# A change to a kernel

A Trainium2 kernel in Tile for eight cores. Each change is traced through the code before it is run; then its result is given, and at the end why.

## The inputs

From the reference program:

~~~python
kernel_name = 'mk_seq_preln_d2_jaxref_r8_1abd85'
~~~

The reference program's inputs, by name, type and shape, before any split over the cores:

~~~text
L0_attn_z: bfloat16 [2, 1024, 128]
L0_attn_wq: bfloat16 [128, 64]
L0_attn_wk: bfloat16 [128, 64]
L0_attn_wv: bfloat16 [128, 64]
L0_attn_fcq_w: bfloat16 [64, 1024]
L0_attn_fcq_b: bfloat16 [1024]
L0_attn_fck_w: bfloat16 [64, 1024]
L0_attn_fck_b: bfloat16 [1024]
L0_attn_fcv_w: bfloat16 [64, 1024]
L0_attn_fcv_b: bfloat16 [1024]
L0_attn_fco_w: bfloat16 [1024, 128]
L0_attn_fco_b: bfloat16 [128]
L0_ffn_router_w: bfloat16 [8, 128]
L0_ffn_up_proj: bfloat16 [8, 128, 256]
L0_ffn_down_proj: bfloat16 [8, 128, 128]
L1_attn_W_kv_down: bfloat16 [128, 128]
L1_attn_W_k_up: bfloat16 [128, 128]
L1_attn_W_v_up: bfloat16 [128, 128]
L1_attn_W_q: bfloat16 [128, 128]
L1_attn_W_q_rope: bfloat16 [128, 32]
L1_attn_W_k_rope: bfloat16 [128, 32]
L1_attn_W_o: bfloat16 [128, 128]
L1_ffn_Wr1: bfloat16 [128, 32]
L1_ffn_br1: bfloat16 [32]
L1_ffn_Wr2: bfloat16 [32, 8]
L1_ffn_br2: bfloat16 [8]
L1_ffn_Ws1: bfloat16 [128, 512]
L1_ffn_bs1: bfloat16 [512]
L1_ffn_Ws2: bfloat16 [512, 128]
L1_ffn_bs2: bfloat16 [128]
L1_ffn_We1: bfloat16 [8, 128, 512]
L1_ffn_be1: bfloat16 [8, 512]
L1_ffn_We2: bfloat16 [8, 512, 128]
L1_ffn_be2: bfloat16 [8, 128]
~~~

## The kernel

This version passes the check below. Parts that the changes do not touch are left out, as marked.

~~~python
import math
import ml_dtypes
import numpy as np
import concourse.bass as bass
import concourse.tile as tile
from concourse import mybir
F32 = mybir.dt.float32
BF = mybir.dt.bfloat16
U32 = mybir.dt.uint32
AF = mybir.ActivationFunctionType
ALU = mybir.AluOpType
AX = mybir.AxisListType
EPS = 1e-5
GROUP = [list(range(8))]
LO, HI = 1e-25, 1e25
def input_shard_spec():
    return {"L0_attn_z": ("core_a", None, None)}
def _tables():
    tab = np.zeros((4, 128, 544), np.float32)
    inv = 1.0 / 10000.0 ** (np.arange(0, 32, 2, dtype=np.float32) / 32)
    p = np.arange(128)
    for c in range(4):
# ... lines 23 to 27 left out
        key = 4 * (p % 32) + p // 32
        qry = 4 * np.arange(32) + c
        tab[c, :, 512:544] = np.where(key[:, None] <= qry[None, :], 0.0, -1e30)
    const = np.zeros((128, 128 + 8), np.float32)
    const[:, :128] = np.eye(128)
    const[:, 128:136] = np.arange(8)
    bfc = np.zeros((64, 1024), np.float32)
    rows = np.arange(64)
    m8 = (rows[:, None] // 8 == np.arange(8)[None, :]).astype(np.float32)
    bfc[:64, 0:1024] = np.repeat(m8, 128, axis=1)
    idn = np.zeros((128, 128 + 1024), np.float32)
    idn[:, :128] = np.eye(128)
    idn[:8, 128:] = np.repeat(np.eye(8), 128, axis=1)
    k = np.arange(512)
    ktok = 4 * (32 * (k // 128) + k % 32) + k % 128 // 32
    nat = np.where(ktok[None, None, :] <= (4 * p[None, :] + np.arange(4)[:, None])[:, :, None], 0.0, -1e30)
    return tab, const, bfc.astype(ml_dtypes.bfloat16), idn.astype(ml_dtypes.bfloat16), nat.astype(ml_dtypes.bfloat16)
def kernel(tc: tile.TileContext, ins: dict, outs: list) -> None:
# ... lines 46 to 61 left out
    ):
        def mtile(dt=F32, name="m"):
            return P.tile([128, 512 if dt == F32 else 1024], dt, name=name, tag="m", bufs=2)
        def stile(name="s"):
            return P.tile([128, 2, 512], F32, name=name, tag="S", bufs=2)
        def atile(name="acc"):
            return P.tile([128, 512], F32, name=name, tag="A", bufs=2)
        def load(name, shape, src, eng, dt=BF):
            t = W.tile(shape, dt, name=name)
            eng.dma_start(out=t[:], in_=src)
            return t
# ... lines 73 to 79 left out
        rows = W.tile([16, 128], BF, name="rows")
# ... lines 81 to 89 left out
        rhs1 = W.tile([128, 352], BF, name="rhs1")
# ... lines 91 to 98 left out
        qw = W.tile([128, 224], BF, name="qw")
# ... lines 100 to 103 left out
        tab = W.tile([128, 544], F32, name="tab")
# ... lines 105 to 108 left out
        wr2b = W.tile([33, 8], BF, name="wr2b")
# ... lines 110 to 113 left out
        we1 = W.tile([128, 9, 512], BF, name="we1")
        we2 = W.tile([128, 9, 4, 128], BF, name="we2")
        b2 = W.tile([128, 128], BF, name="b2")
        idb = idn[:]
        hm8 = bfc[:].rearrange("p (h q) -> p h q", h=8)
        idf = const[:, 0:128]
        iota8 = const[:, 128:136]
        E = {}
        safe = False
        mhalf = W.tile([128, 8], F32, name="mhalf")
        zva = W.tile([128, 8, 65], BF, name="zva")
        fcvT = W.tile([128, 8, 128], BF, name="fcvT")
        xo = W.tile([128, 2, 128], BF, name="xo")
        st = W.tile([128, 10, 6], F32, name="st")
        mv = W.tile([128, 10, 2], F32, name="mv")
        rstd = W.tile([128, 10], F32, name="rstd")
        zn = W.tile([128, 10, 128], BF, name="zn")
        zT = W.tile([128, 10, 128], BF, name="zT")
        wT = W.tile([64, 2, 128], BF, name="wT")
        keff = W.tile([128, 8, 128], BF, name="keff")
        qeff = W.tile([128, 8, 128], BF, name="qeff")
        bT = W.tile([128, 16], BF, name="bT")
        MX = [qeff, keff]
        qh = [W.tile([128, 8, 128], BF, name=f"qh{i}") for i in range(2)]
        Q2 = [W.tile([128, 16, 128], BF, name=f"q2_{i}") for i in range(2)]
        one = W.tile([128, 1], F32, name="one")
        def root(sl):
            n = sl.stop - sl.start
            nc.vector.tensor_scalar(out=rstd[:, sl], in0=mv[:, sl, 1], scalar1=EPS, scalar2=None, op0=ALU.add)
            return gp.tensor_tensor(out=rstd[:, sl], in0=rstd[:, sl], in1=mhalf[:, 0:n], op=ALU.pow)
        def stats(sl, src):
            for s in range(sl.start, sl.stop):
                nc.vector.bn_stats(out=st[:, s, :], in_=src(s))
        def aggr(sl):
            for s in range(sl.start, sl.stop):
                nc.vector.bn_aggr(out=mv[:, s, :], in_=st[:, s, :])
        def norm(sl, src):
            for s in range(sl.start, sl.stop):
                nc.vector.tensor_scalar(out=zn[:, s, :], in0=src(s), scalar1=mv[:, s, 0:1], scalar2=rstd[:, s:s + 1],
                                        op0=ALU.subtract, op1=ALU.mult)
        def own(s):
            return xo[:, s, :]
        def tok(s):
            return xa[:, s - 2, :]
        def qh_half(i, a, copy):
            ps = mtile()
            nc.tensor.matmul(ps[:], lhsT=rows[0:8, :], rhs=sel8[:, 512 * a:512 * a + 512], start=True, stop=False, skip_group_check=True)
            for k in range(4):
                nc.tensor.matmul(ps[:, 128 * k:128 * k + 128], lhsT=qeff[:, 4 * a + k, :], rhs=zT[:, i, :], start=False, stop=True,
                                 skip_group_check=True)
            copy(qh[i][:, 4 * a:4 * a + 4, :].rearrange("p j q -> p (j q)"), ps[:])
        def q2_half(i, a, copy):
            pe, po = mtile(), mtile()
            for k in range(4):
                j = 4 * a + k
                for o, p_ in ((0, pe), (64, po)):
                    nc.tensor.matmul(p_[:, 128 * k:128 * k + 128], lhsT=keff[o:o + 64, j, :], rhs=qh[i][o:o + 64, j, :],
                                     start=True, stop=True)
            dst = Q2[i][:, 8 * a:8 * a + 8, :].rearrange("p (j o) q -> p o j q", o=2)
            copy(dst[:, 0], pe[:].rearrange("p (j q) -> p j q", j=4))
            nc.vector.tensor_copy(dst[:, 1], po[:].rearrange("p (j q) -> p j q", j=4))
        def qk0(i, g, t):
            s_ = stile()
            for b in range(2):
                nc.tensor.matmul(s_[:, b, :], lhsT=zT[:, 2 + t, :],
                                 rhs=Q2[i][:, 8 * g + 4 * b:8 * g + 4 * b + 4, :].rearrange("p h q -> p (h q)"),
                                 start=True, stop=not safe)
                if safe:
                    nc.tensor.matmul(s_[:, b, :], lhsT=E["neg1"],
                                     rhs=MX[g][0:16, 4 * b:4 * b + 4, :].rearrange("p h q -> p (h q)"), start=False, stop=True)
            return s_
        def block_max(mxn):
            mxb = wt("mxb", [128, 16], BF)
            nc.vector.tensor_copy(mxb[:], mxn[:])
            ps = mtile(BF)
            nc.tensor.transpose(ps[0:16, 0:128], mxb[:], idb)
            mxT = xa[0:16, 1, :]
            nc.vector.tensor_copy(mxT, ps[0:16, 0:128])
            for g in range(2):
                nc.vector.tensor_tensor(out=MX[g][0:16, :, :], in0=idb[0:16, 8 * g:8 * g + 8].unsqueeze(2).to_broadcast([16, 8, 128]),
                                        in1=mxT.unsqueeze(1).to_broadcast([16, 8, 128]), op=ALU.mult)
        def max0(i):
            mxn = wt("mxn", [128, 16])
            for h in range(16):
                s_ = stile()
                for b in range(2):
                    nc.tensor.matmul(s_[:, b, :], lhsT=Q2[i][:, h, :], rhs=zT[:, 2 + 4 * b:6 + 4 * b, :].rearrange("p t k -> p (t k)"),
                                     start=True, stop=True)
                nc.vector.tensor_reduce(out=mxn[:, h:h + 1], in_=s_[:].rearrange("p b c -> p (b c)"), op=ALU.max, axis=AX.X)
            block_max(mxn)
        def max1(i, parts):
            mxn = wt("mxn", [128, 16])
            n = len(parts)
            for h in range(16):
                s_ = stile()
                for b, (kt, diag, _) in enumerate(parts):
# ... lines 210 to 212 left out
                    if diag:
                        nc.tensor.matmul(s_[:, b, :], lhsT=idb, rhs=wrm[:], start=False, stop=True)
                nc.vector.tensor_reduce(out=mxn[:, h:h + 1], in_=s_[:, 0:n, :].rearrange("p b c -> p (b c)"), op=ALU.max, axis=AX.X)
            block_max(mxn)
        wrm = W.tile([128, 512], BF, name="wrm")
        def busy(n):
            ps = atile()
            for _ in range(n):
                nc.tensor.matmul(ps[:], lhsT=wrm[:, 0:128], rhs=wrm[:], start=True, stop=True)
        ET = mybir.EngineType
        with tc.manual_schedule(engines={ET.PE, ET.Activation, ET.DVE, ET.Pool}):
# ... lines 224 to 256 left out
            ps = P.tile([128, 1024], BF, name="ztp", tag="A", bufs=2)
# ... lines 258 to 264 left out
            ps = P.tile([128, 1024], BF, name="ztp", tag="A", bufs=2)
# ... lines 266 to 274 left out
        def values():
            ps = mtile()
            for s in range(8):
                nc.tensor.matmul(ps[:, 64 * s:64 * s + 64], lhsT=zT[:, 2 + s, :], rhs=wv[:], start=True, stop=True)
            nc.vector.tensor_copy(zva[:, :, 0:64], ps[:].rearrange("p (s c) -> p s c", s=8))
        PT = [W.tile([128, 4, 16, 128], BF, name=f"ptd{i}") for i in range(2)]
        PTF = PT[0]
        VA = [W.tile([128, 4, 16, 9], BF, name=f"va{i}") for i in range(2)]
        h1T = [W.tile([33, 128], F32, name=f"h1T{i}") for i in range(2)]
        snd = [W.tile([128, 384], BF, name=f"snd{i}") for i in range(2)]
        gwb = [W.tile([128, 128], BF, name=f"gwb{i}") for i in range(2)]
        gw = [W.tile([128, 8], F32, name=f"gw{i}") for i in range(2)]
        for i in range(2):
            E[f"qb{i}"] = W.tile([128, 16, 128], BF, name=f"qb{i}")
        def late_consts():
# ... lines 290 to 300 left out
            for e in range(9):
                gp.tensor_tensor(out=we1[:, e, :], in0=we1[:, e, :], in1=wb[:, e, :], op=ALU.subtract)
            sy.dma_start(out=we1[0:1, 0:8, :], in_=ins["L1_ffn_be1"].rearrange("(o e) i -> o e i", o=1))
            sy.dma_start(out=we1[0:1, 8, :], in_=ins["L1_ffn_bs1"][:].rearrange("(o i) -> o i", o=1))
            for t in range(1, 4):
                gp.memset(PT[1][:, t, :, 0:32 * t], 0.0)
        def pool_consts():
            gp.memset(fcvT[:], 0.0)
            gp.memset(b2[:], 0.0)
            for i in range(2):
# ... lines 311 to 313 left out
                gp.memset(h1T[i][32:33, :], 1.0)
                gp.memset(gwb[i][:], 0.0)
                gp.memset(gwb[i][:, 8:9], 1.0)
                gp.memset(wt(f"xnd{i}", [128, 128])[:, 0:1], 1.0)
            for t in range(1, 4):
                gp.memset(PT[0][:, t, :, 0:32 * t], 0.0)
        def late_prep():
            for w in (rhs1, qw):
                gp.tensor_copy(w[:, 160:192], w[:, 64:96])
                gp.tensor_scalar(out=w[:, 192:208], in0=w[:, 80:96], scalar1=-1.0, scalar2=None, op0=ALU.mult)
                gp.tensor_copy(w[:, 208:224], w[:, 64:80])
            xb = W.tile([128, 2, 128], F32, name="xb")
            gp.tensor_tensor(out=xb[:], in0=xo[:], in1=fcob[:].unsqueeze(1).to_broadcast([128, 2, 128]), op=ALU.add)
            wr1f = W.tile([128, 32], F32, name="wr1f")
            wr2f = W.tile([33, 8], F32, name="wr2f")
            mskb = W.tile([128, 32], BF, name="mskb")
            E["wr1f"], E["wr2f"], E["mskb"] = wr1f, wr2f, mskb
            gp.tensor_tensor(out=wr1f[:], in0=wr1b[:], in1=wr1c[:], op=ALU.subtract)
            gp.tensor_copy(wr1f[0:1, :], br1b[:])
            gp.tensor_copy(wr2f[:], wr2b[:])
# ... lines 334 to 338 left out
            wkdT = W.tile([128, 128], BF, name="wkdT")
            rw0T = W.tile([128, 8], F32, name="rw0T")
# ... lines 341 to 351 left out
            U = W.tile([128, 8, 128], BF, name="U")
# ... lines 353 to 355 left out
                for k in range(4):
                    j = 4 * g + k
                    nc.tensor.matmul(ps[:, 128 * k:128 * k + 128], lhsT=fcvT[:, j, :], rhs=fco[:, j, :], start=True, stop=True)
                nc.vector.tensor_copy(U[:, 4 * g:4 * g + 4, :].rearrange("p j c -> p (j c)"), ps[:])
                yield
            ps = mtile()
            for j in range(8):
                nc.tensor.matmul(ps[:, 0:128], lhsT=bT[:, 8 + j:9 + j].to_broadcast([128, 128]), rhs=fco[:, j, :], start=(j == 0), stop=(j == 7))
            xres = W.tile([128, 2, 128], F32, name="xres")
            E["xres"] = xres
            nc.vector.tensor_tensor(out=xres[:], in0=xb[:], in1=ps[:, 0:128].unsqueeze(1).to_broadcast([128, 2, 128]), op=ALU.add)
            yield
            ps = mtile()
            nc.tensor.matmul(ps[:, 0:352], lhsT=wkdT[:], rhs=rhs1[:], start=True, stop=True)
            kvw = W.tile([128, 352], BF, name="kvw")
            E["kvw"] = kvw
            nc.vector.tensor_copy(kvw[:], ps[:, 0:352])
            yield
        rec = W.tile([128, 2, 32], F32, name="rec")
        def wt(name, shape, dt=F32):
            if name not in E:
                E[name] = W.tile(shape, dt, name=name)
            return E[name]
        def exp0(s_, t):
            pt = K.tile([128, 8, 128], BF, name="pt", tag="pt", bufs=7)
            nc.scalar.activation(pt[:].rearrange("p h q -> p (h q)"), s_[:].rearrange("p b c -> p (b c)"), AF.Exp, scale=0.125)
            return pt
        def av0(i, g, t, pt, acc):
            for h in range(8):
                a, k = acc[h // 4], h % 4
                nc.tensor.matmul(a[:, 65 * k:65 * k + 65], lhsT=pt[:, h, :], rhs=zva[:, t, :],
                                 start=(t == 0 and k == 0), stop=(t == 7), skip_group_check=True)
        def end0(i, g, acc):
            ctxT = wt(f"ctxT{i}", [128, 8, 128], BF)
            cn = K.tile([128, 8, 64], BF, name="cn")
            for b in range(2):
                av = acc[b][:, 0:260].rearrange("p (h d) -> p h d", d=65)
                rc = rec[:, i, 8 * g + 4 * b:8 * g + 4 * b + 4]
                nc.vector.reciprocal(rc, av[:, :, 64])
                nc.vector.tensor_tensor(out=cn[:, 4 * b:4 * b + 4, :], in0=av[:, :, 0:64], in1=rc.unsqueeze(2).to_broadcast([128, 4, 64]), op=ALU.mult)
            yield
            tp = mtile(BF)
            for k in range(4):
                nc.tensor.transpose(tp[:, 128 * k:128 * k + 128], cn[:, 2 * k:2 * k + 2, :].rearrange("p h d -> p (h d)"), idb)
            nc.vector.tensor_copy(ctxT[:, 4 * g:4 * g + 4, :].rearrange("p j q -> p (j q)"), tp[:, 0:512])
            yield
            yield
        def layernorm(x, key, ptile):
            s6 = wt("s6" + key, [128, 6])
            m2 = wt("m2" + key, [128, 2])
            rs = wt("rs" + key, [128, 1])
            rs2 = wt("rs2" + key, [128, 1])
            xn = wt("xn" + key, [128, 128])
            nc.vector.bn_stats(out=s6[:], in_=x)
            nc.vector.bn_aggr(out=m2[:], in_=s6[:])
            nc.vector.tensor_scalar(out=rs[:], in0=m2[:, 1:2], scalar1=EPS, scalar2=None, op0=ALU.add)
            nc.gpsimd.tensor_tensor(out=rs2[:], in0=rs[:], in1=mhalf[:, 0:1], op=ALU.pow)
            lo = 1 if key[0] == "d" else 0
            nc.vector.tensor_scalar(out=xn[:, lo:128], in0=x[:, lo:128], scalar1=m2[:, 0:1], scalar2=rs2[:], op0=ALU.subtract, op1=ALU.mult)
            yield
            ps = ptile()
            nc.tensor.transpose(ps[:, 0:128], xn[:], idf)
            return ps
        def gates(key, ix, x, sc, g1):
            ixf = wt("ixf" + key, [128, 2])
            t = wt("t" + key, [128, 1])
            w2 = wt("w2" + key, [128, 2])
            g2 = wt("g2" + key, [128, 8])
            nc.scalar.activation(t[:], x[:], AF.Tanh, scale=sc)
            nc.vector.tensor_copy(ixf[:], ix[:, 0:2])
            nc.vector.tensor_scalar(out=w2[:, 0:1], in0=t[:], scalar1=1.0, scalar2=0.25, op0=ALU.add, op1=ALU.mult)
            nc.vector.tensor_scalar(out=w2[:, 1:2], in0=t[:], scalar1=-0.25, scalar2=0.25, op0=ALU.mult, op1=ALU.add)
            nc.vector.tensor_scalar(out=g1[:], in0=iota8, scalar1=ixf[:, 0:1], scalar2=w2[:, 0:1], op0=ALU.is_equal, op1=ALU.mult)
            nc.vector.tensor_scalar(out=g2[:], in0=iota8, scalar1=ixf[:, 1:2], scalar2=w2[:, 1:2], op0=ALU.is_equal, op1=ALU.mult)
            nc.vector.tensor_tensor(out=g1[:], in0=g1[:], in1=g2[:], op=ALU.add)
        def moe0(i):
            key = f"a{i}"
            ctxT = E[f"ctxT{i}"]
            ps = mtile()
            for j in range(8):
                nc.tensor.matmul(ps[:, 0:128], lhsT=ctxT[:, j, :], rhs=E["U"][:, j, :], start=(j == 0), stop=(j == 7))
            x1 = wt(f"x1_{i}", [128, 128])
            nc.vector.tensor_tensor(out=x1[:], in0=ps[:, 0:128], in1=E["xres"][:, i, :], op=ALU.add)
            ps = yield from layernorm(x1[:], key, mtile)
            xT = wt("xT" + key, [128, 128], BF)
            xTf = wt("xTf" + key, [128, 128])
            nc.vector.tensor_copy(xT[:], ps[:, 0:128])
            nc.vector.tensor_copy(xTf[:], ps[:, 0:128])
            yield
            lg = wt("lg" + key, [128, 8])
            mx = wt("mx" + key, [128, 8])
            ix = wt("ix" + key, [128, 8], U32)
            dd = wt("dd" + key, [128, 1])
            g1 = wt("g1" + key, [128, 8])
            def upmm(s_, g, off):
                for k in range(4):
                    nc.tensor.matmul(s_[:, 128 * k:128 * k + 128], lhsT=upw[:, 4 * g + k, off:off + 128], rhs=xT[:], start=True, stop=True)
            def silu(g, sg, su):
                th = wt(f"th{g}", [128, 512], BF)
                nc.scalar.activation(th[:], sg[:], AF.Tanh, scale=0.5)
                us = su
                if i == 1:
                    us = wt(f"us{g}", [128, 512], BF)
                    nc.scalar.copy(us[:], su[:])
                return th, us
            def product(g, th, sg, us):
                u = wt(f"u{g}", [128, 512], BF)
                nc.vector.scalar_tensor_tensor(out=u[:], in0=th[:], scalar=1.0, in1=sg[:], op0=ALU.add, op1=ALU.mult)
                hid = wt(f"hid{g}", [128, 512], BF)
                nc.vector.tensor_tensor(out=hid[:], in0=u[:], in1=us[:], op=ALU.mult)
                return hid
            ps = mtile()
            nc.tensor.matmul(ps[:, 0:8], lhsT=xTf[:], rhs=E["rw0T"][:], start=True, stop=True)
            nc.vector.tensor_copy(lg[:], ps[:, 0:8])
            sg = mtile()
            upmm(sg, 0, 0)
            yield
            su = mtile()
            upmm(su, 0, 128)
            th, us = silu(0, sg, su)
            nc.vector.max(out=mx[:], in_=lg[:])
            nc.vector.max_index(out=ix[:], in_max=mx[:], in_values=lg[:])
            nc.vector.tensor_tensor(out=dd[:], in0=mx[:, 0:1], in1=mx[:, 1:2], op=ALU.subtract)
            yield
            hids = [product(0, th, sg, us)]
            if i == 0:
                yield
                yield
            sg = mtile()
            upmm(sg, 1, 0)
            yield
            su = mtile()
            upmm(su, 1, 128)
            th, us = silu(1, sg, su)
            gates(key, ix, dd, 0.5, g1)
            yield
            hids.append(product(1, th, sg, us))
            yield
            if i == 0:
                yield
                yield
            x2 = wt(f"x2_{i}", [128, 128])
            x2b = wt(f"x2b_{i}", [128, 128])
            for g in range(2):
                ps = mtile()
                for k in range(4):
                    nc.tensor.matmul(ps[:, 128 * k:128 * k + 128], lhsT=hids[g][:, 128 * k:128 * k + 128],
                                     rhs=dnw[:, 4 * g + k, :], start=True, stop=True)
                for k in range(4):
                    ei = 4 * g + k
                    pk = ps[:, 128 * k:128 * k + 128]
                    if ei == 1:
                        nc.vector.tensor_scalar(out=x2b[:], in0=pk, scalar1=g1[:, 1:2], scalar2=None, op0=ALU.mult)
                        continue
                    dst = x2b if ei % 2 else x2
                    nc.vector.scalar_tensor_tensor(out=dst[:], in0=pk, scalar=g1[:, ei:ei + 1],
                                                   in1=(x1 if ei == 0 else dst)[:], op0=ALU.mult, op1=ALU.add)
                yield
            nc.vector.tensor_tensor(out=x2[:], in0=x2[:], in1=x2b[:], op=ALU.add)
        def qkv1(i):
            key = f"b{i}"
            ps = yield from layernorm(E[f"x2_{i}"][:], key, mtile)
            sd = snd[i]
            nc.vector.tensor_copy(sd[:, 256:384], ps[:, 0:128])
            xT = sd[:, 256:384]
            yield
            kvw = E["kvw"]
            pk, pq = mtile(), mtile()
            for p_, w in ((pk, kvw), (pq, qw)):
                nc.tensor.matmul(p_[0:96, 0:128], lhsT=w[:, 0:96], rhs=xT, start=True, stop=True)
                nc.tensor.matmul(p_[0:96, 128:256], lhsT=w[:, 96:192], rhs=xT, start=True, stop=True)
                nc.tensor.matmul(p_[64:96, 256:384], lhsT=w[:, 192:224], rhs=xT, start=True, stop=True)
            cs = tab[64:96, 128 * i:128 * i + 128]
            sn = tab[64:96, 256 + 128 * i:256 + 128 * i + 128]
            t1 = wt("t1" + key, [128, 2, 128])
            t2 = wt("t2" + key, [128, 2, 128])
            qn = wt("qn" + key, [64, 2, 128], BF)
            if i == 1:
                nc.scalar.copy(sd[0:64, 0:256], pk[0:64, 0:256])
            else:
                nc.vector.tensor_copy(sd[0:64, 0:256], pk[0:64, 0:256])
            for a, p_ in ((0, pk), (1, pq)):
                if a == 1:
                    (nc.scalar.copy if i == 1 else nc.vector.tensor_copy)(qn[:].rearrange("p a q -> p (a q)"), pq[0:64, 0:256])
                nc.vector.tensor_tensor(out=t1[64:96, a, :], in0=p_[64:96, 0:128], in1=cs, op=ALU.mult)
                nc.vector.tensor_tensor(out=t2[64:96, a, :], in0=p_[64:96, 256:384], in1=sn, op=ALU.mult)
                if a == 0:
                    nc.vector.tensor_tensor(out=sd[64:96, 0:256].rearrange("p (a q) -> p a q", a=2),
                                            in0=t1[64:96, 0:1, :].to_broadcast([32, 2, 128]),
                                            in1=t2[64:96, 0:1, :].to_broadcast([32, 2, 128]), op=ALU.add)
            ev = wt(f"ev{i}", [128, 8, 384], BF)
            with tc.collective(replica_groups=GROUP, shared_outs=[ev[:]], sems=1) as cc:
                cc.remote_dma_broadcast_einops(ev[:], sd[:], remote_sem=cc.sems[0], repeat="R p f -> S p R f")
                cc.wait_inc(cc.sems[0], 16, acquire=[ev[:]])
            Qb = wt(f"qb{i}", [128, 16, 128], BF)
            qr = wt("qr" + key, [128, 128], BF)
            nc.vector.tensor_tensor(out=qr[64:96], in0=t1[64:96, 1, :], in1=t2[64:96, 1, :], op=ALU.add)
            for a in range(2):
                nc.vector.tensor_tensor(out=Qb[0:64, 8 * a:8 * a + 8, :], in0=hm8,
                                        in1=qn[:, a:a + 1, :].to_broadcast([64, 8, 128]), op=ALU.mult)
                E[f"qdone{i}"] = nc.vector.tensor_copy(Qb[64:96, 8 * a:8 * a + 8, :], qr[64:96].unsqueeze(1).to_broadcast([32, 8, 128]))
            yield
        def recv1(i):
            kvw = E["kvw"]
            kg = wt(f"kg{i}", [128, 12, 128], BF)
            nc.vector.tensor_copy(kg[:].rearrange("p f (c r) -> p f c r", c=4),
                                  E[f"ev{i}"][:, bass.ds(bidx * 4, 4), :].rearrange("p c (f r) -> p f c r", r=32))
            ps = atile() if i == 0 else mtile()
            yield
            for t in range(4):
                nc.tensor.matmul(ps[:, 128 * t:128 * t + 128], lhsT=kg[:, 8 + t, :], rhs=kvw[:, 224:352], start=True, stop=True)
            E[f"va{i}"] = (nc.scalar.copy if i == 0 else nc.vector.tensor_copy)(VA[i][:, :, :, 0:8], ps[:].rearrange("p (t h d) -> p t h d", t=4, h=16))
            yield
        SC = 1.0 / math.sqrt(40.0)
        def chunks1(diag):
            for t in range(4):
                lo = 32 * t if diag else 0
                if 128 - lo > 64:
                    yield t, lo, 0, 8
                    yield t, lo, 8, 16
                else:
                    yield t, lo, 0, 16
# ... lines 578 to 594 left out
        def exp1(s_, PTt, t, lo, h0, h1):
            n = 128 - lo
            nh = (h1 - h0) // 2
            nc.scalar.activation(PTt[:, t, h0:h1, lo:128].rearrange("p (b h) q -> p b h q", b=2),
                                 s_[:, :, 0:nh * n].rearrange("p b (h q) -> p b h q", h=nh), AF.Exp, scale=SC)
        def av1(acc, PTt, V, t, h0, h1, first, last):
            for h in range(h0, h1):
                nc.tensor.matmul(acc[:, 9 * h:9 * h + 9], lhsT=PTt[:, t, h, :], rhs=V[:, t, h, :],
                                 start=(first and h == 0), stop=last, skip_group_check=True)
        def end1(i, acc):
            key = f"c{i}"
            av = acc[:, 0:144].rearrange("p (h d) -> p h d", d=9)
            rc = rec[:, i, 16:32]
            nc.vector.reciprocal(rc, av[:, :, 8])
            an = wt("an" + key, [128, 16, 8], BF)
            nc.vector.tensor_tensor(out=an[:], in0=av[:, :, 0:8], in1=rc.unsqueeze(2).to_broadcast([128, 16, 8]), op=ALU.mult)
            yield
            tp = acc[:, 256:320].bitcast(BF)
            nc.tensor.transpose(tp, an[:].rearrange("p h d -> p (h d)"), idb)
            aT = wt("aT" + key, [128, 128], BF)
            nc.vector.tensor_copy(aT[:], tp)
            yield
            nc.tensor.matmul(acc[:, 384:512], lhsT=aT[:], rhs=wo[:], start=True, stop=True)
            x3 = wt(f"x3_{i}", [128, 128])
            nc.vector.tensor_tensor(out=x3[:], in0=acc[:, 384:512], in1=E[f"x2_{i}"][:], op=ALU.add)
        def attn1(i, parts):
            seq = [(kt, dg, PTt) + c for kt, dg, PTt in parts for c in chunks1(dg)]
            if safe:
                max1(i, parts)
            acc = atile()
            n = len(seq)
            ss = {}
            def qk(k):
                if k < n:
                    kt, dg, PTt, t, lo, h0, h1 = seq[k]
                    ss[k] = qk1(i, kt, dg, t, lo, h0, h1)
            qk(0)
            qk(1)
            tl = seq[-1][3]
            def av(k):
                kt, dg, PTt, t, lo, h0, h1 = seq[k]
                av1(acc, PTt, VA[kt], t, h0, h1, k == 0, kt == parts[-1][0] and t == tl)
            for k in range(n):
                kt, dg, PTt, t, lo, h0, h1 = seq[k]
                exp1(ss.pop(k), PTt, t, lo, h0, h1)
                if k:
                    av(k - 1)
                qk(k + 2)
                yield
            av(n - 1)
            yield
            yield from end1(i, acc)
        def router1(i):
            key = f"d{i}"
            xT = wt("xT" + key, [128, 128], BF)
            ps = yield from layernorm(E[f"x3_{i}"][:], key, mtile)
            xTf = wt("xTf" + key, [128, 128])
            nc.vector.tensor_copy(xT[:], ps[:, 0:128])
            nc.vector.tensor_copy(xTf[:], ps[:, 0:128])
            yield
            ps = mtile()
            nc.tensor.matmul(ps[0:32, 0:128], lhsT=E["wr1f"][:], rhs=xTf[:], start=True, stop=True)
            nc.vector.tensor_scalar(out=h1T[i][0:32, :], in0=ps[0:32, 0:128], scalar1=0.0, scalar2=None, op0=ALU.max)
            yield
            nc.tensor.matmul(ps[:, 128:136], lhsT=h1T[i][:], rhs=E["wr2f"][:], start=True, stop=True)
            lg = wt("lg" + key, [128, 8])
            mx = wt("mx" + key, [128, 8])
            ix = wt("ix" + key, [128, 8], U32)
            tt = wt("tt" + key, [128, 8])
            ee = wt("ee" + key, [128, 2, 8])
            sm = wt("sm" + key, [128, 1])
            pd = wt("pd" + key, [128, 1])
            g1 = wt("g1" + key, [128, 8])
            nc.vector.tensor_copy(lg[:], ps[:, 128:136])
            nc.vector.max(out=mx[:], in_=lg[:])
            nc.vector.tensor_scalar(out=tt[:], in0=mx[:], scalar1=mx[:, 0:1], scalar2=None, op0=ALU.subtract)
            nc.scalar.activation(tt[:], tt[:], AF.Tanh, scale=0.5)
            nc.vector.max_index(out=ix[:], in_max=mx[:], in_values=lg[:])
            yield
            nc.vector.tensor_scalar(out=ee[:, 0, :], in0=tt[:], scalar1=1.0, scalar2=None, op0=ALU.add)
            nc.vector.tensor_scalar(out=ee[:, 1, :], in0=tt[:], scalar1=-1.0, scalar2=1.0, op0=ALU.mult, op1=ALU.add)
            nc.vector.reciprocal(ee[:, 1, :], ee[:, 1, :])
            nc.vector.tensor_tensor(out=ee[:, 0, :], in0=ee[:, 0, :], in1=ee[:, 1, :], op=ALU.mult)
            nc.vector.tensor_reduce(out=sm[:], in_=ee[:, 0, :], op=ALU.add, axis=AX.X)
            nc.vector.reciprocal(sm[:], sm[:])
            nc.vector.scalar_tensor_tensor(out=pd[:], in0=ee[:, 0, 0:1], scalar=ee[:, 0, 1:2], in1=sm[:], op0=ALU.subtract, op1=ALU.mult)
            gates(key, ix, pd, 0.25, g1)
            nc.vector.tensor_scalar(out=gw[i][:, 0:8], in0=g1[:], scalar1=2.0, scalar2=None, op0=ALU.mult)
            nc.vector.tensor_scalar(out=gwb[i][:, 0:8], in0=g1[:], scalar1=2.0, scalar2=None, op0=ALU.mult)
            yield
            ptr = ps[:, 256:320].bitcast(BF)
            nc.tensor.transpose(ptr, gwb[i][:], idb)
            gT = wt("gT" + key, [128, 128], BF)
            nc.vector.tensor_copy(gT[:], ptr)
            yield
        def experts1(i):
            key = f"d{i}"
            xT = E["xT" + key]
            pairs = [[0, 1], [2, 3], [4, 5], [6, 7], [8]]
            hid = {}
            def up(es):
                ne = len(es)
                s_ = stile()
                for b, e in enumerate(es):
                    for k in range(4):
                        nc.tensor.matmul(s_[:, b, 128 * k:128 * k + 128], lhsT=we1[:, e, 128 * k:128 * k + 128], rhs=xT[:],
                                         start=True, stop=True)
                hd = K.tile([128, 2, 4, 128], BF, name="hid1", tag="pt", bufs=7)
                nc.scalar.activation(hd[:, 0:ne].rearrange("p b k q -> p b (k q)"), s_[:, 0:ne, :], AF.Silu)
                for b, e in enumerate(es):
                    hid[e] = hd[:, b]
            y = wt("y" + key, [128, 128])
            y2 = wt("y2" + key, [128, 128])
            yb = wt(f"yb{i}", [128, 128], BF)
            def down(es):
                pd_ = atile()
                for j, e in enumerate(es):
                    for k in range(4):
                        nc.tensor.matmul(pd_[:, 128 * j:128 * j + 128], lhsT=hid[e][:, k, :], rhs=we2[:, e, k, :], start=(k == 0),
                                         stop=(k == 3 and e != 8), skip_group_check=True)
                    if e == 8:
                        nc.tensor.matmul(pd_[:, 128 * j:128 * j + 128], lhsT=E["gT" + key][:], rhs=b2[:], start=False, stop=True, skip_group_check=True)
                for j, e in enumerate(es):
                    pj = pd_[:, 128 * j:128 * j + 128]
                    g = None if e == 8 else gw[i][:, e:e + 1]
                    if e == 8:
                        nc.vector.tensor_tensor(out=yb[:], in0=pj, in1=y[:], op=ALU.add)
                    elif e == 1:
                        nc.vector.tensor_scalar(out=y2[:], in0=pj, scalar1=g, scalar2=None, op0=ALU.mult)
                    else:
                        dst = y2 if e % 2 else y
                        nc.vector.scalar_tensor_tensor(out=dst[:], in0=pj, scalar=g, in1=(E[f"x3_{i}"] if e == 0 else dst)[:],
                                                       op0=ALU.mult, op1=ALU.add)
                    if e == 7:
                        nc.vector.tensor_tensor(out=y[:], in0=y[:], in1=y2[:], op=ALU.add)
            for k in range(3):
                up(pairs[k])
                yield
            down([0, 1, 2, 3])
            yield
            up(pairs[3])
            yield
            up(pairs[4])
            yield
            down([4, 5, 6, 7])
            down([8])
            yield
            yg = W.tile([128, 8, 128], BF, name=f"yg{i}") if f"yg{i}" not in E else E[f"yg{i}"]
            E[f"yg{i}"] = yg
            with tc.collective(replica_groups=GROUP, shared_outs=[yg[:]], sems=1) as cc:
                cc.remote_dma_broadcast_einops(yg[:], yb[:], remote_sem=cc.sems[0], repeat="R p f -> S p R f")
                cc.wait_inc(cc.sems[0], 16, acquire=[yg[:]])
            ov = out.rearrange("b (i p c) d -> i p b c d", i=2, p=128, c=4)[i]
            nc.sync.dma_start(out=ov, in_=yg[:].rearrange("p (b c) d -> p b c d", b=2))
        def layer0():
            seq = [(i, g, t) for i in range(2) for g in range(2) for t in range(8)]
            n = len(seq)
            ss = {}
            def qk(k):
                if k < n:
                    ss[k] = qk0(*seq[k])
            ss[0], ss[1] = pre
            acc = None
            for k in range(n):
                i, g, t = seq[k]
                if t == 0:
                    acc = (atile(), atile())
                pt = exp0(ss.pop(k), t)
                qk(k + 2)
                if k == 0:
                    values()
                    qh_half(0, 1, nc.vector.tensor_copy)
                    q2_half(0, 1, nc.vector.tensor_copy)
                    late_consts()
                if k == 2:
                    for a in range(2):
                        qh_half(1, a, nc.vector.tensor_copy)
                        q2_half(1, a, nc.vector.tensor_copy)
                    run(late_prep())
                av0(i, g, t, pt, acc)
                if t == 7:
                    with tc.high_priority():
                        run(end0(i, g, acc))
                    if g == 1 and i == 0:
                        run(moe0(i))
                        run(qkv1(i))
        def run(g, n=None):
            while n is None or n > 0:
                if next(g, g) is g:
                    break
                n = None if n is None else n - 1
        def both(*gs):
            for g in gs:
                yield from g
        ext = W.tile([128, 4], F32, name="ext")
        allbad = W.tile([128, 8, 2], BF, name="allbad")
        flag = W.tile([128, 1], mybir.dt.int32, name="flag")
        def check():
            ones = W.tile([128, 128], BF, name="ones")
            okb = W.tile([128, 2], BF, name="okb")
            nbad = W.tile([128, 2], BF, name="nbad")
            gp.memset(ones[:], 1.0)
            allrec = rec[:].rearrange("p i h -> p (i h)")
            nc.vector.tensor_reduce(out=ext[:, 0:1], in_=allrec, op=ALU.max, axis=AX.X)
            nc.vector.tensor_reduce(out=ext[:, 1:2], in_=allrec, op=ALU.min, axis=AX.X)
            nc.vector.tensor_scalar(out=ext[:, 2:3], in0=ext[:, 0:1], scalar1=HI, scalar2=None, op0=ALU.is_le)
            nc.vector.tensor_scalar(out=ext[:, 3:4], in0=ext[:, 1:2], scalar1=LO, scalar2=None, op0=ALU.is_ge)
            nc.vector.tensor_tensor(out=okb[:, 0:1], in0=ext[:, 2:3], in1=ext[:, 3:4], op=ALU.mult)
            ps = mtile()
            nc.tensor.matmul(ps[:, 0:1], lhsT=ones[:], rhs=okb[:, 0:1], start=True, stop=True)
            nc.vector.tensor_scalar(out=nbad[:], in0=ps[:, 0:1].to_broadcast([128, 2]), scalar1=-1.0, scalar2=128.0, op0=ALU.mult, op1=ALU.add)
            with tc.collective(replica_groups=GROUP, shared_outs=[allbad[:]], sems=1) as cc:
                cc.remote_dma_broadcast_einops(allbad[:], nbad[:], remote_sem=cc.sems[0], repeat="R p f -> S p R f")
                cc.wait_inc(cc.sems[0], 16, acquire=[allbad[:]])
        layer0()
        A = attn1(0, [(0, True, PT[0])])
        M = both(moe0(1), qkv1(1))
        with tc.manual_schedule(engines={ET.DVE}):
            with tc.high_priority():
                run(M, 2)
            run(recv1(0))
            run(A, 7)
            with tc.high_priority():
                run(M)
        gens = {"x": A, "k": recv1(1), "r": router1(0), "a": attn1(1, [(0, False, PTF), (1, True, PT[1])]),
                "e": experts1(0), "t": router1(1), "f": experts1(1)}
        def merge(order):
            for g in order:
                if g == "c":
                    check()
                elif g.isupper():
                    run(gens[g.lower()])
                else:
                    run(gens[g], 1)
        with tc.manual_schedule(engines={ET.PE, ET.Activation, ET.DVE}):
            merge("ax" "ax" "ax" "axr" "ak" "ak" "ar" "ar" "ar" "ar" "ar" "a" "a" "a")
            merge("XKR" "a" "e" "a" "e" "a" "a" "t" "e" "t" "e" "e" "c" "e" "f" "t" "f" "e" "t" "f" "t" "E" "t" "F")
        assert all(next(g, None) is None for g in gens.values())
        nc.vector.tensor_reduce(out=ext[:, 0:1], in_=allbad[:, :, 0], op=ALU.add, axis=AX.X)
        nc.vector.tensor_copy(flag[:], ext[:, 0:1])
        rv = nc.values_load(flag[0:1, 0:1], min_val=0, max_val=1024)
        with tc.If(rv > 0, preferred_fallthrough_block=False):
            safe = True
            E["neg1"] = xa[0:16, 0, :]
            nc.vector.memset(E["neg1"], -1.0)
            sy.dma_start(out=wrm[:], in_=nat_d[bass.ds(cidx, 1)].rearrange("o p w -> (o p) w"))
            for t in range(1, 4):
                gp.memset(PT[0][:, t, :, 0:32 * t], 0.0)
            for i in range(2):
                max0(i)
                for g in range(2):
                    acc = (atile(), atile())
                    for t in range(8):
                        av0(i, g, t, exp0(qk0(i, g, t), t), acc)
                    run(end0(i, g, acc))
                run(moe0(i))
                run(qkv1(i))
                run(recv1(i))
            parts = [[(0, True, PT[0])], [(0, False, PTF), (1, True, PT[1])]]
            for i in range(2):
                run(attn1(i, parts[i]))
                run(router1(i))
                run(experts1(i))
~~~

## The check

Each version is built for the chip and then run in the instruction-level simulator with its race detector on. The run must end, and the outputs must be finite and agree with the reference within bounds. A version can fail by a data race, a semaphore race, a deadlock, NaN or inf, wrong values, a read of memory that it has not written, or a refusal by the build. The simulator fills memory that was never written with NaN and refuses most reads of bytes that still belong to an earlier tile. Tile gives a tile its slot at its first write; tiles of one tag take their slots in the order in which the code first writes them, while other ready work may be reordered; a deadlock over slots is found when the kernel is built.

## Change 1, to the kernel above

~~~diff
--- before.py
+++ after.py
@@ -416,18 +416,18 @@
             ps = ptile()
             nc.tensor.transpose(ps[:, 0:128], xn[:], idf)
             return ps
-        def gates(key, ix, x, sc, g1):
+        def masks(key, ix, half):
             ixf = wt("ixf" + key, [128, 2])
+            m1, m2, ga, gb = (wt(n + key, [128, 8]) for n in ("m1", "mm2", "ga", "gb"))
+            nc.vector.tensor_copy(ixf[:], ix[:, 0:2])
+            nc.vector.tensor_scalar(out=m1[:], in0=iota8, scalar1=ixf[:, 0:1], scalar2=half, op0=ALU.is_equal, op1=ALU.mult)
+            nc.vector.tensor_scalar(out=m2[:], in0=iota8, scalar1=ixf[:, 1:2], scalar2=half, op0=ALU.is_equal, op1=ALU.mult)
+            nc.vector.tensor_tensor(out=ga[:], in0=m1[:], in1=m2[:], op=ALU.add)
+            nc.vector.tensor_tensor(out=gb[:], in0=m1[:], in1=m2[:], op=ALU.subtract)
+        def gates(key, x, sc, g):
             t = wt("t" + key, [128, 1])
-            w2 = wt("w2" + key, [128, 2])
-            g2 = wt("g2" + key, [128, 8])
             nc.scalar.activation(t[:], x[:], AF.Tanh, scale=sc)
-            nc.vector.tensor_copy(ixf[:], ix[:, 0:2])
-            nc.vector.tensor_scalar(out=w2[:, 0:1], in0=t[:], scalar1=1.0, scalar2=0.25, op0=ALU.add, op1=ALU.mult)
-            nc.vector.tensor_scalar(out=w2[:, 1:2], in0=t[:], scalar1=-0.25, scalar2=0.25, op0=ALU.mult, op1=ALU.add)
-            nc.vector.tensor_scalar(out=g1[:], in0=iota8, scalar1=ixf[:, 0:1], scalar2=w2[:, 0:1], op0=ALU.is_equal, op1=ALU.mult)
-            nc.vector.tensor_scalar(out=g2[:], in0=iota8, scalar1=ixf[:, 1:2], scalar2=w2[:, 1:2], op0=ALU.is_equal, op1=ALU.mult)
-            nc.vector.tensor_tensor(out=g1[:], in0=g1[:], in1=g2[:], op=ALU.add)
+            nc.vector.scalar_tensor_tensor(out=g, in0=E["gb" + key][:], scalar=t[:], in1=E["ga" + key][:], op0=ALU.mult, op1=ALU.add)
         def moe0(i):
             key = f"a{i}"
             ctxT = E[f"ctxT{i}"]
@@ -478,6 +478,7 @@
             nc.vector.tensor_tensor(out=dd[:], in0=mx[:, 0:1], in1=mx[:, 1:2], op=ALU.subtract)
             yield
             hids = [product(0, th, sg, us)]
+            masks(key, ix, 0.25)
             if i == 0:
                 yield
                 yield
@@ -487,7 +488,7 @@
             su = mtile()
             upmm(su, 1, 128)
             th, us = silu(1, sg, su)
-            gates(key, ix, dd, 0.5, g1)
+            gates(key, dd, 0.5, g1[:])
             yield
             hids.append(product(1, th, sg, us))
             yield
@@ -661,26 +662,24 @@
             mx = wt("mx" + key, [128, 8])
             ix = wt("ix" + key, [128, 8], U32)
             tt = wt("tt" + key, [128, 8])
-            ee = wt("ee" + key, [128, 2, 8])
             sm = wt("sm" + key, [128, 1])
             pd = wt("pd" + key, [128, 1])
-            g1 = wt("g1" + key, [128, 8])
             nc.vector.tensor_copy(lg[:], ps[:, 128:136])
             nc.vector.max(out=mx[:], in_=lg[:])
             nc.vector.tensor_scalar(out=tt[:], in0=mx[:], scalar1=mx[:, 0:1], scalar2=None, op0=ALU.subtract)
-            nc.scalar.activation(tt[:], tt[:], AF.Tanh, scale=0.5)
             nc.vector.max_index(out=ix[:], in_max=mx[:], in_values=lg[:])
             yield
-            nc.vector.tensor_scalar(out=ee[:, 0, :], in0=tt[:], scalar1=1.0, scalar2=None, op0=ALU.add)
-            nc.vector.tensor_scalar(out=ee[:, 1, :], in0=tt[:], scalar1=-1.0, scalar2=1.0, op0=ALU.mult, op1=ALU.add)
-            nc.vector.reciprocal(ee[:, 1, :], ee[:, 1, :])
-            nc.vector.tensor_tensor(out=ee[:, 0, :], in0=ee[:, 0, :], in1=ee[:, 1, :], op=ALU.mult)
-            nc.vector.tensor_reduce(out=sm[:], in_=ee[:, 0, :], op=ALU.add, axis=AX.X)
+            nc.scalar.activation(tt[:], tt[:], AF.Tanh, scale=-0.5)
+            masks(key, ix, 0.5)
+            nc.vector.tensor_scalar(out=tt[:], in0=tt[:], scalar1=1.0, scalar2=None, op0=ALU.add)
+            nc.vector.reciprocal(tt[:], tt[:])
+            nc.vector.tensor_reduce(out=sm[:], in_=tt[:], op=ALU.add, axis=AX.X)
+            nc.vector.tensor_scalar(out=sm[:], in0=sm[:], scalar1=-4.0, scalar2=None, op0=ALU.add)
             nc.vector.reciprocal(sm[:], sm[:])
-            nc.vector.scalar_tensor_tensor(out=pd[:], in0=ee[:, 0, 0:1], scalar=ee[:, 0, 1:2], in1=sm[:], op0=ALU.subtract, op1=ALU.mult)
-            gates(key, ix, pd, 0.25, g1)
-            nc.vector.tensor_scalar(out=gw[i][:, 0:8], in0=g1[:], scalar1=2.0, scalar2=None, op0=ALU.mult)
-            nc.vector.tensor_scalar(out=gwb[i][:, 0:8], in0=g1[:], scalar1=2.0, scalar2=None, op0=ALU.mult)
+            nc.vector.scalar_tensor_tensor(out=pd[:], in0=tt[:, 1:2], scalar=1.0, in1=sm[:], op0=ALU.subtract, op1=ALU.mult)
+            yield
+            gates(key, pd, -0.25, gw[i][:, 0:8])
+            nc.vector.tensor_copy(gwb[i][:, 0:8], gw[i][:, 0:8])
             yield
             ptr = ps[:, 256:320].bitcast(BF)
             nc.tensor.transpose(ptr, gwb[i][:], idb)
@@ -727,14 +726,10 @@
                                                        op0=ALU.mult, op1=ALU.add)
                     if e == 7:
                         nc.vector.tensor_tensor(out=y[:], in0=y[:], in1=y2[:], op=ALU.add)
-            for k in range(3):
+            for k in range(5):
                 up(pairs[k])
                 yield
             down([0, 1, 2, 3])
-            yield
-            up(pairs[3])
-            yield
-            up(pairs[4])
             yield
             down([4, 5, 6, 7])
             down([8])
@@ -800,6 +795,7 @@
             nc.vector.tensor_scalar(out=ext[:, 2:3], in0=ext[:, 0:1], scalar1=HI, scalar2=None, op0=ALU.is_le)
             nc.vector.tensor_scalar(out=ext[:, 3:4], in0=ext[:, 1:2], scalar1=LO, scalar2=None, op0=ALU.is_ge)
             nc.vector.tensor_tensor(out=okb[:, 0:1], in0=ext[:, 2:3], in1=ext[:, 3:4], op=ALU.mult)
+            yield
             ps = mtile()
             nc.tensor.matmul(ps[:, 0:1], lhsT=ones[:], rhs=okb[:, 0:1], start=True, stop=True)
             nc.vector.tensor_scalar(out=nbad[:], in0=ps[:, 0:1].to_broadcast([128, 2]), scalar1=-1.0, scalar2=128.0, op0=ALU.mult, op1=ALU.add)
@@ -817,18 +813,16 @@
             with tc.high_priority():
                 run(M)
         gens = {"x": A, "k": recv1(1), "r": router1(0), "a": attn1(1, [(0, False, PTF), (1, True, PT[1])]),
-                "e": experts1(0), "t": router1(1), "f": experts1(1)}
+                "e": experts1(0), "t": router1(1), "f": experts1(1), "c": check()}
         def merge(order):
             for g in order:
-                if g == "c":
-                    check()
-                elif g.isupper():
+                if g.isupper():
                     run(gens[g.lower()])
                 else:
                     run(gens[g], 1)
         with tc.manual_schedule(engines={ET.PE, ET.Activation, ET.DVE}):
-            merge("ax" "ax" "ax" "axr" "ak" "ak" "ar" "ar" "ar" "ar" "ar" "a" "a" "a")
-            merge("XKR" "a" "e" "a" "e" "a" "a" "t" "e" "t" "e" "e" "c" "e" "f" "t" "f" "e" "t" "f" "t" "E" "t" "F")
+            merge("ax" "ax" "ax" "axr" "ak" "ak" "ar" "ar" "ar" "ar" "ar" "ar" "a" "a")
+            merge("XKR" "aeaeaateecte" "fteCfteetft" "ftffF")
         assert all(next(g, None) is None for g in gens.values())
         nc.vector.tensor_reduce(out=ext[:, 0:1], in_=allbad[:, :, 0], op=ALU.add, axis=AX.X)
         nc.vector.tensor_copy(flag[:], ext[:, 0:1])
~~~

### Trace

1. The diff in order.
 - `gates` is split into `masks(key, ix, half)`, which makes `m1`, `mm2`, `ga`, `gb` of [128, 8], and `gates(key, x, sc, g)`, one Tanh and one `scalar_tensor_tensor`.
 - `moe0` calls `masks(key, ix, 0.25)` after the first `product`, then `gates(key, dd, 0.5, g1[:])`.
 - `router1` loses `ee` and `g1`, moves and negates the Tanh, rewrites the softmax difference `pd`, gains a yield, and writes `gw[i]` directly.
 - `experts1` runs all five `up` before any `down`; tag "pt" (7 slots) and tag "S" (2) are touched.
 - `check` gets a yield and becomes generator "c".
 - Both `merge` strings change.

2. Gate algebra. The old form was w0 = 0.25(t+1), w1 = 0.25 - 0.25t, g = w0·[j=ix0] + w1·[j=ix1]. The new one has m1 = 0.25·[j=ix0], m2 = 0.25·[j=ix1], and g = (m1 - m2)·t + (m1 + m2). These are equal term by term. The router formerly doubled g into `gw` and `gwb`; half = 0.5 contains that factor. `gwb` is now a bf16 copy of the fp32 `gw`, rounding the same value.

3. Router algebra. With u = mx_j - mx_0 ≤ 0 and h = tanh(u/2), the old `ee` row was (1+h)/(1-h) = e^u, and pd = (1 - e^u1)/S with S the sum. The new Tanh has scale -0.5 and gives -h, so `tt` becomes 1 - h in [1, 2], and its reciprocal r is in [0.5, 1]. Then e^u = 2r - 1, and sum(r) over eight columns is S/2 + 4; adding -4.0 leaves S/2. Column 0 gives r = 1, so S/2 ≥ 0.5 and the reciprocal is finite. New pd = (r1 - 1)/(S/2) = -(1 - e^u1)/S, the negated old value; `gates(key, pd, -0.25, ...)` restores the sign. The cancellation costs only a few fp32 roundings. Values agree.

4. Does any name collide in `E`? `wt` returns an existing tile when the name exists. `layernorm` owns "m2" + key, and the change uses "mm2". For "a0" the names are m1a0, mm2a0, gaa0, gba0; for "d1" m1d1, mm2d1, gad1, gbd1. No printed name equals one of these. late_prep's hidden lines are not judged. Space grows by 16 tiles of 32 B = 512 B and shrinks by four `w2` (32 B), four `g2` (128 B), two `ee` (128 B) and two `g1` (64 B), so 160 B net.

5. Operand legality. `masks` mixes a pointer scalar `ixf[:, 0:1]` with an immediate `half`. The Trainium skill's page on DVE scalar operands says that an immediate is fp32 whatever the other scalar's dtype, so the mix is described. `scalar_tensor_tensor` with `scalar=t[:]` takes a [128, 1] fp32 operand. All these tiles start at partition 0, so the quadrant hang condition is not met.

6. Who writes before the reads? In `moe0`, `max_index` precedes a yield, then `masks` reads `ix`; `gates` comes a segment later and reads `ga`, `gb`. In `router1`, `tt` is written in segment 4, Tanh rewrites it in segment 5, and DVE adds to it after that; Tile inserts the cross-engine waits from these accesses. `gw[i]` is fully written in segment 6, eight columns. `gwb` columns 8 and up come from `pool_consts`' memsets.

7. Segment counts. `router1` now has yields: layernorm 1, xT 2, h1T 3, logits 4, pd 5, gates 6, gT 7. In merge one, r runs once in "axr" and six times in "ar", seven in all, so gT of "d0" exists; R ends it. The count of a is 3 + 1 + 2 + 6 + 2 = 14, as before. `attn1(0)` has 6 chunks, 10 segments; 7 ran earlier, so the third x writes `x3_0` before the first r.

8. Merge two by hand. a, e1, a, e2, a, a: these are a's segments 15 to 18, the last writing `x3_1`. Then t1, which reads `x3_1`; e3, e4, c1, t2, e5. Then f1, t3, e6, C, f2, t4, e7, e8, t5, f3, t6. Then f4, t7, f5, f6, F. f1 reads xTd1, written in t2. f6 is `down([0,1,2,3])` and reads `gw[1]`, written in t6. F's `down([8])` reads gTd1, written in t7. e6 and e7 read `gw[0]` and gTd0 from merge one. `t` has one empty tail left, which the assertion's `next` consumes.

9. Is "pt" overrun? e1 to e5 hold five slots, f1 takes a sixth. e6 reads experts 0 to 3 and frees two, leaving four; f2 makes five; e7 reads 4 to 8 and frees three, leaving two. f3, f4, f5 make five. The maximum is 6 of 7. Layer 0's `pt` tiles have all been read by `av0` earlier. In the safe branch experts run alone with five. No slot cycle.

10. "S", "m" and "A". Attention's lookahead ends with its 14 chunks, all within merge one, so each `up` writes a tile and its Silu drains it. In "m": t2's layernorm tile is drained in t2, t3's `ps` lives until t7, and C's `ps` takes the other slot; no third live tile. In merge one, `recv1(1)` finishes its tile at the second k, before r2. In "A": a's acc is last read in its segment 18, before e6's `pd_`; e7's two tiles drain in order. Every wait points to earlier code, so the manual PE, Activation and DVE orders form no cycle.

11. `check`. c1 comes after a's segment 16, which writes the last `rec[:, 1, 16:32]`, so the full 64 columns are written. `ones`, `okb`, `nbad` are made in the body, which starts at c1. C's matmul reads `ones` and `okb`, both written there. The collective sits wholly after the yield, and still precedes e8's and F's on every core; `allbad` is read after the merges.

12. Removed names: `ee` and the router's `g1` have no remaining reader in the printed lines; `gates`' callers are the two converted ones. That question is closed.

13. Weighing. No fault has been found. The riskiest new access is the sixth live "pt" tile at f1, closed by `bufs=7` and by e6 standing before f2. Next is the negated router difference, closed by scale -0.25. The forecast is a pass, with small room for a build limit not visible in the printed lines.

Verdict before the run: it passes the check (chance of passing: 88 in 100).

### Result

The version passed the check.

## Why change 1 passed

A near version read memory that it had not written, or went out of bounds:

~~~text
concourse.bass_interp.WorkerFailure: Worker process crashed during simulation: 1 (exit code 1), 2 (exit code 1), 3 (exit code 1), 4 (exit code 1), 5 (exit code 1), 6 (exit code 1), 7 (exit code 1), 8 (exit code 1)
Worker 1 raised RuntimeError: Attempt to read data for sbuf tensor gw1_316 (id: 65) accessed memory that's uninitialized
(The other workers' errors are in this exception's `raised`, and on stderr.)
~~~

From that version to this one:

~~~diff
--- before.py
+++ after.py
@@ -727,12 +727,8 @@
                     if e == 7:
                         nc.vector.tensor_tensor(out=y[:], in0=y[:], in1=y2[:], op=ALU.add)
-            for k in range(3):
+            for k in range(5):
                 up(pairs[k])
                 yield
             down([0, 1, 2, 3])
-            yield
-            up(pairs[3])
-            yield
-            up(pairs[4])
             yield
             down([4, 5, 6, 7])
@@ -827,5 +823,5 @@
         with tc.manual_schedule(engines={ET.PE, ET.Activation, ET.DVE}):
             merge("ax" "ax" "ax" "axr" "ak" "ak" "ar" "ar" "ar" "ar" "ar" "ar" "a" "a")
-            merge("XKR" "a" "e" "a" "e" "a" "a" "t" "e" "e" "e" "c" "t" "e" "f" "t" "ff" "C" "t" "e" "t" "f" "t" "E" "f" "t" "F")
+            merge("XKR" "aeaeaateecte" "fteCfteetft" "ftffF")
         assert all(next(g, None) is None for g in gens.values())
         nc.vector.tensor_reduce(out=ext[:, 0:1], in_=allbad[:, :, 0], op=ALU.add, axis=AX.X)
~~~

Rule from the code: a generator's segment runs when the `merge` string calls it, so a reader must stand after its writer there. The most fragile place is `gw[1]`. It is written whole by `gates(key, pd, -0.25, gw[i][:, 0:8])` in `router1`'s sixth segment, and no printed line fills it earlier.

In this version `experts1` runs five `up` segments first, so `down([0, 1, 2, 3])`, which reads `gw[i][:, e:e + 1]`, is the sixth. The strings `"fteCfteetft" "ftffF"` give f1, t3, e6, C, f2, t4, e7, e8, t5, f3, t6, f4, t7, f5, f6, F: f6 follows t6, and t7 too.

In the near version `for k in range(3):` made that `down` the fourth segment. Its string runs t1 to t3, f1 before t3, then f2, f3, C, t4, e, t5, f4, t6. So f4 reads `gw[1]` one call before t6 writes it. The message names tensor `gw1_316` as read uninitialized and names no instruction. The printed reads of `gw[1]` are those in `down` and the copy into `gwb[1]`; that copy follows the write in t6, and f4 is the first `down` with i = 1, so f4 is the reader. The kernel before the change was protected because its `F` came after all six t calls, and its gates stood in t5.

On a chip. No chip run of this version is shown, and a pass in the simulator leaves that open.

The trace in hindsight. The forecast was right. Step 8 decided it: it ran the second string call by call and put f6, the reader of `gw[1]`, after t6. Recounted, its order holds, as do 14 calls of a in step 7, six live "pt" tiles in step 9 and 512 - 352 = 160 B of data, before any padding, in step 4. No step's conclusion is false; step 6's "a segment later" is exact only for i = 1, since for i = 0 three yields stand between `masks` and `gates`, and the order of write and read is the same. Step 13 ranked the sixth "pt" tile as riskiest, while the near run shows the `gw[1]` order to be the fragile one; step 8 had closed it. Steps 4 and 10 lean on left-out lines (`late_prep`, and `qk1` for the attention tiles), and the pass of the check, its build included, settles both.

To carry over. When a change adds a yield to one generator or regroups segments in another that reads its results, number the segments of both anew and run the merge string by hand, checking that each write call stands before the first reading call.
